# A change to a kernel

A Trainium2 kernel in raw Bass. Each change is traced through the code before it is run; then its result is given, and at the end why.

## The inputs

From the reference program:

~~~python
kernel_name = 'mk_conv_attn_hybrid_d4_conv_nchw512_r4_86cd5a'
~~~

The reference program's inputs, by name, type and shape:

~~~text
x: float32 [16, 128, 32, 32]
L0_conv_w_channel: float32 [1, 1, 5]
L0_conv_w_spatial: float32 [1, 2, 5, 5]
L0_conv_w_temporal: float32 [1, 1, 5]
L1_conv_w1: float32 [1, 3, 3, 3]
L1_conv_w2: float32 [1, 1, 3, 3]
L1_conv_fc1_w: float32 [8, 128]
L1_conv_fc2_w: float32 [128, 8]
L2_attn_Wq: float32 [128, 128]
L2_attn_Wk: float32 [128, 32]
L2_attn_Wv: float32 [128, 32]
L2_attn_Wo: float32 [128, 128]
L2_ffn_Wg: float32 [128, 8]
L2_ffn_bg: float32 [8]
L2_ffn_W1: float32 [8, 128, 512]
L2_ffn_b1: float32 [8, 512]
L2_ffn_W2: float32 [8, 256, 128]
L2_ffn_b2: float32 [8, 128]
L3_attn_wq_w: float32 [128, 128]
L3_attn_wq_b: float32 [128]
L3_attn_wk_w: float32 [128, 128]
L3_attn_wk_b: float32 [128]
L3_attn_wv_w: float32 [128, 128]
L3_attn_wv_b: float32 [128]
L3_attn_phazor_re: float32 [8, 16]
L3_attn_phazor_im: float32 [8, 16]
L3_attn_amplitude: float32 [8]
L3_attn_last_conv_re: float32 [8, 16, 16]
L3_attn_last_conv_im: float32 [8, 16, 16]
L3_ffn_Wg: float32 [128, 8]
L3_ffn_bg: float32 [8]
L3_ffn_W1: float32 [8, 128, 192]
L3_ffn_b1: float32 [8, 192]
L3_ffn_W2: float32 [8, 192, 128]
L3_ffn_b2: float32 [8, 128]
~~~

## The kernel

This version passes the check below. Parts that the changes do not touch are left out, as marked.

~~~python
from contextlib import ExitStack
import concourse.bass as bass
from concourse import mybir
F32 = mybir.dt.float32
BF16 = mybir.dt.bfloat16
U32 = mybir.dt.uint32
ALU = mybir.AluOpType
ACT = mybir.ActivationFunctionType
AX = mybir.AxisListType
P = 128
IMAGES = 16
C = 128
SIDE = 32
PX = SIDE * SIDE
TOK = IMAGES * PX
TILES = PX // P
HALF = 512
EPS_T = 1e-5
E = 8
def ds(at, n):
    return bass.ds(at, n)
def allocator(nc, ctx):
    def sb(name, shape, dt=F32):
        return ctx.enter_context(nc.sbuf_tensor(name, shape, dt))
    def ps(name, shape, dt=F32):
        return ctx.enter_context(nc.psum_tensor(name, shape, dt))
    def sem(name):
        return nc.alloc_semaphore(name)
    return sb, ps, sem
# ... lines 30 to 32 left out
TIME = 8
PER_STEP = IMAGES // TIME
TAPS = 5
EPS_G = 1e-5
CH_GROUP = 4
SQUEEZED = 8
def convolution_stage(nc, T, ident, dram):
    with ExitStack() as ctx:
        sb, ps, sem = allocator(nc, ctx)
        X = sb("a_x", [P, IMAGES * PX])
# ... lines 43 to 46 left out
        wide = T[:, TOK // 2:TOK // 2 + P * TAPS].rearrange("p (o k) -> p o k", k=TAPS)
# ... lines 48 to 61 left out
        rows = sb("a_rows", [2 * SIDE, IMAGES, SIDE + TAPS - 1])
        ones = sb("a_ones", [P, TAPS, P])
# ... lines 64 to 83 left out
        w1 = sb("a_w1", [P, 27])
        w2 = sb("a_w2", [P, 9])
# ... lines 86 to 96 left out
        map_dram = nc.dram_tensor("a_map", [2, IMAGES, PX], F32, kind="Internal").ap()
        x_in = [sem(f"a_x_in{t}") for t in range(TIME)]
        weights_in = sem("a_weights_in")
        const = sem("a_const")
        step = sem("a_step")
# ... lines 102 to 117 left out
        spread = sem("a_spread")
# ... lines 119 to 126 left out
        gated = sem("a_gated")
# ... lines 128 to 130 left out
        WEIGHTS = 7
        block = ctx.enter_context(nc.Block())
# ... lines 133 to 203 left out
            def link(ins):
                count[0] += 1
                ins.then_inc(step, 1)
                dve.wait_ge(step, count[0])
# ... lines 208 to 430 left out
HEADS = 8
KV = 2
GROUP = HEADS // KV
DK = 16
STACK = 6 * DK
SPLIT_Q = (0, 0, 1, 0, 1, 2)
SPLIT_K = (0, 1, 0, 2, 1, 0)
STEPS = KV * 2 * TILES
MAXES = GROUP * TILES
MAX_PER_STEP = 5
FINISH_FILLS = {"wo0": 0, "wo1": 1, "x20": 10, "x21": 11, "logits": 12}
PREPARE_FILLS = {"xt0": 2, "xt1": 3, "q0": 4, "q1": 5, "k0": 6, "k1": 7, "v": 8, "mt0": 30}
OWN_FILLS = {"mt1": 14}
USES = len(FINISH_FILLS) + len(PREPARE_FILLS) + len(OWN_FILLS)
def attention_stage(nc, T, xT_dram, gates, ident, dram):
    with ExitStack() as ctx:
        sb, ps, sem = allocator(nc, ctx)
# ... lines 448 to 465 left out
        rest = sb("b_rest", [P, 2, HALF])
# ... lines 467 to 485 left out
        w1 = sb("b_w1", [P, TILES])
        w2 = sb("b_w2", [P, TILES])
# ... lines 488 to 492 left out
        q_dram = nc.dram_tensor("b_q_parts", [2, 3, P, PX], BF16, kind="Internal").ap()
        k_dram = nc.dram_tensor("b_k_parts", [2, 3, KV * DK, PX], BF16, kind="Internal").ap()
        m_dram = nc.dram_tensor("b_m_parts", [2, 3, HEADS * PX], BF16, kind="Internal").ap()
        loaded = sem("b_loaded")
# ... lines 497 to 526 left out
        t_added = sem("b_t_added")
        xT_copied = sem("b_xT_copied")
        g_step = sem("b_g_step")
# ... lines 530 to 549 left out
        def positive(eng, s, value):
            if not (isinstance(value, int) and value <= 0):
                eng.wait_ge(s, value)
# ... lines 553 to 575 left out
        block = ctx.enter_context(nc.Block())
# ... lines 577 to 991 left out
BLOCKS = TOK // HALF
BT = HALF // P
def mixture_stage(nc, T, xT_dram, gates, ident, W1, b1, W2, b2, gated, out=None):
    hidden = W2.shape[1]
    if gated:
        n_units = E * hidden // P
        tiles_of = [[[(u // 2, (u % 2) * P, P)], [(u // 2, hidden + (u % 2) * P, P)]] for u in range(n_units)]
        pieces_of = [[(2 * e, 0, P), (2 * e + 1, 0, P)] for e in range(E)]
        rows_of = [[(u // 2, (u % 2) * P, P)] for u in range(n_units)]
        ring_h, ring_a = 2, 4
    else:
        n_units = E * hidden // P
        rest = hidden - P
        rows_of = []
        for pair in range(E // 2):
            a, b = 2 * pair, 2 * pair + 1
            rows_of += [[(a, 0, P)], [(b, 0, P)], [(a, P, rest), (b, P, rest)]]
        tiles_of = [[r] for r in rows_of]
        pieces_of = [[(3 * (e // 2) + e % 2, 0, P), (3 * (e // 2) + 2, (e % 2) * rest, rest)] for e in range(E)]
        ring_h, ring_a = 4, 6
    per_unit = 2 if gated else 1
    needs = [max(u for u, _, _ in pieces) for pieces in pieces_of]
    pre = "c" if gated else "e"
    with ExitStack() as ctx:
        sb, ps, sem = allocator(nc, ctx)
        w1 = sb(pre + "_w1", [P, n_units, per_unit, P])
        w2 = sb(pre + "_w2", [P, n_units, C])
        bias = sb(pre + "_bias", [P, n_units, per_unit])
        b2_in = sb(pre + "_b2_in", [3, E, C])
        b2_part = [sb(f"{pre}_b2_part{k}", [3, E, C], BF16) for k in range(3)]
        b2_rest = [sb(f"{pre}_b2_rest{k}", [3, E, C]) for k in range(2)]
        b2_rows = sb(pre + "_b2_rows", [3, E, C], BF16)
        ones = sb(pre + "_ones", [3, P], BF16)
        xb = sb(pre + "_xb", [P, 2, HALF])
        half_way = sb(pre + "_half_way", [P, 2, HALF])
        act_buf = sb(pre + "_act", [P, ring_a, HALF])
        total = sb(pre + "_total", [P, 2, HALF])
        turned = sb(pre + "_turned", [P, 2, HALF])
        ps_h = ps(pre + "_ps_h", [P, ring_h, per_unit, HALF])
        ps_y = ps(pre + "_ps_y", [P, 2, HALF])
        ps_t = ps(pre + "_ps_t", [P, HALF])
        w_in = sem(pre + "_w_in")
        one_set = sem(pre + "_one_set")
        b2_step = sem(pre + "_b2_step")
        x_in = [sem(f"{pre}_x_in{k}") for k in range(2)]
        x_used = sem(pre + "_x_used")
        h_ready = sem(pre + "_h_ready")
        half_done = sem(pre + "_half_done")
        a_ready = sem(pre + "_a_ready")
        y_ready = sem(pre + "_y_ready")
        y_added = sem(pre + "_y_added")
        turn_ready = sem(pre + "_turn_ready")
        turn_done = sem(pre + "_turn_done")
        out_sent = [sem(f"{pre}_out_sent{k}") for k in range(2)]
        n_loads = sum(len(t) for unit in tiles_of for t in unit) * 2 + sum(len(r) for r in rows_of) + 1
        def positive(eng, s, value):
            if not (isinstance(value, int) and value <= 0):
                eng.wait_ge(s, value)
        def blocks(eng, body):
            for k in range(2):
                body(0, k)
            with eng.Fori(1, IMAGES) as image:
                for k in range(2):
                    body(image, k)
        def number(image, k):
            return 2 * image + k
        def before(image, k):
            if k:
                return image, 0
            return None if isinstance(image, int) and image == 0 else (image - 1, 1)
        block = ctx.enter_context(nc.Block())
        @block.sync
        def _(sp):
            with nc.allow_non_contiguous_dma("biases, one hidden unit to a partition"):
                for u, tiles in enumerate(tiles_of):
                    for k, parts in enumerate(tiles):
                        at = 0
                        for e, first, count in parts:
                            sp.dma_start(w1[:, u, k, at:at + count], W1[e, :, first:first + count]).then_inc(w_in, 16)
                            sp.dma_start(bias[at:at + count, u, k:k + 1],
                                         b1[e, first:first + count].rearrange("(p a) -> p a", a=1)).then_inc(w_in, 16)
                            at += count
            for u, parts in enumerate(rows_of):
                at = 0
                for e, first, count in parts:
                    sp.dma_start(w2[at:at + count, u, :], W2[e, first:first + count, :]).then_inc(w_in, 16)
                    at += count
            sp.dma_start(b2_in[:], b2.rearrange("(a e) c -> a e c", a=1).broadcast_to([3, E, C])).then_inc(w_in, 16)
            def body(image, k):
                b = number(image, k)
                positive(sp, x_used, b - 1)
                sp.dma_start(xb[:, k], xT_dram[:, ds(b * HALF, HALF)]).then_inc(x_in[k], 16)
                if out is not None and before(image, k):
                    send(*before(image, k))
            def send(image, k):
                sp.wait_ge(turn_done, number(image, k) + 1)
                sp.dma_start(out.rearrange("i c y x -> c i (y x)")[:, ds(image, 1), k * HALF:(k + 1) * HALF],
                             turned[:, k].rearrange("c (a p) -> c a p", a=1)).then_inc(out_sent[k], 16)
# ... lines 1090 to 1095 left out
        def _(pool):
            pool.memset(ones[:], 1.0).then_inc(one_set, 1)
        @block.vector
        def _(dve):
            dve.wait_ge(w_in, 16 * n_loads)
            left = b2_in
            steps = 0
            for k in range(3):
                nc.vector.tensor_copy(b2_part[k][:], left[:]).then_inc(b2_step, 1)
                steps += 1
                dve.wait_ge(b2_step, steps)
                if k < 2:
                    nc.vector.tensor_tensor(b2_rest[k][:], left[:], b2_part[k][:], ALU.subtract).then_inc(b2_step, 1)
                    steps += 1
                    dve.wait_ge(b2_step, steps)
                    left = b2_rest[k]
            for k in range(3):
                if k == 0:
                    ins = nc.vector.tensor_scalar(b2_rows[:], b2_part[0][:], ident[0:3, 0:1], None, ALU.mult)
                else:
                    ins = nc.vector.scalar_tensor_tensor(b2_rows[:], b2_part[k][:], ident[0:3, k:k + 1],
                                                         b2_rows[:], ALU.mult, ALU.add)
                ins.then_inc(b2_step, 1)
                steps += 1
                dve.wait_ge(b2_step, steps)
            def multiply(b, u):
                at = b * n_units + u
                dve.wait_ge(half_done, at + 1)
                if not (isinstance(b, int) and b * E + u // 2 - 2 < 0):
                    dve.wait_ge(y_ready, b * E + u // 2 - 1)
                nc.vector.scalar_tensor_tensor(
                    act_buf[:, u % ring_a], ps_h[:, u % ring_h, 1], bias[:, u, 1:2], half_way[:, u % 2],
                    ALU.add, ALU.mult).then_inc(a_ready, 1)
            def add_expert(b, k, e):
                at = b * E + e
                dve.wait_ge(y_ready, at + 1)
                positive(dve, y_added, at)
                if e == 0 and out is not None:
                    positive(dve, turn_ready, b - 1)
                for j in range(BT):
                    tt = T[:, ds(b * HALF + j * P, P)]
                    own = total[:, k, j * P:(j + 1) * P]
                    last = nc.vector.scalar_tensor_tensor(
                        tt if e == E - 1 and out is None else own, ps_y[:, e % 2, j * P:(j + 1) * P],
                        gates[:, ds((b * BT + j) * E + e, 1)], tt if e == 0 else own, ALU.mult, ALU.add)
                last.then_inc(y_added, 1)
            def body(image, k):
                b = number(image, k)
                for e in range(E):
                    if gated:
                        multiply(b, 2 * e)
                        multiply(b, 2 * e + 1)
                    if e:
                        add_expert(b, k, e - 1)
                add_expert(b, k, E - 1)
            blocks(dve, body)
        @block.scalar
        def _(act):
            act.wait_ge(w_in, 16 * n_loads)
            def body(image, k):
                b = number(image, k)
                for u in range(n_units):
                    at = b * n_units + u
                    act.wait_ge(h_ready, at + 1)
                    if gated:
                        positive(act, a_ready, at - 1)
                        nc.scalar.activation(half_way[:, u % 2], ps_h[:, u % ring_h, 0], ACT.Silu,
                                             bias=bias[:, u, 0:1]).then_inc(half_done, 1)
                    else:
                        if u % 3 == 0 and not (isinstance(b, int) and b * (E // 2) + u // 3 < 2):
                            act.wait_ge(y_ready, b * E + 2 * (u // 3) - 2)
                        nc.scalar.activation(act_buf[:, u % ring_a], ps_h[:, u % ring_h, 0], ACT.Gelu,
                                             bias=bias[:, u, 0:1]).then_inc(a_ready, 1)
                    if out is not None and u == 5 and before(image, k):
                        turn_out(*before(image, k))
            def turn_out(image, k):
                act.wait_ge(turn_ready, number(image, k) + 1)
                positive(act, out_sent[k], 16 * image)
                nc.scalar.activation(turned[:, k], ps_t[:], ACT.Copy).then_inc(turn_done, 1)
            blocks(act, body)
            if out is not None:
                turn_out(IMAGES - 1, 1)
        @block.tensor
        def _(pe):
            pe.wait_ge(w_in, 16 * n_loads)
            pe.wait_ge(one_set, 1)
            pe.wait_ge(b2_step, 8)
            def unit(b, k, u):
                at = b * n_units + u
                positive(pe, a_ready, at - ring_h + 1)
                for t in range(per_unit):
                    last = nc.tensor.matmul(ps_h[:, u % ring_h, t], w1[:, u, t], xb[:, k], start=True, stop=True)
                last.then_inc(h_ready, 1)
            def expert(b, e):
                at = b * E + e
                positive(pe, y_added, at - 1)
                pe.wait_ge(a_ready, b * n_units + needs[e] + 1)
                for n, (u, first, rows) in enumerate(pieces_of[e]):
                    for j in range(BT):
                        nc.tensor.matmul(
                            ps_y[:, e % 2, j * P:(j + 1) * P],
                            act_buf[first:first + rows, u % ring_a, j * P:(j + 1) * P],
                            w2[first:first + rows, u], start=(n == 0 and j == 0), stop=False,
                            skip_group_check=True)
                nc.tensor.matmul(ps_y[:, e % 2], ones[:], b2_rows[:, e:e + 1].broadcast_to([3, BT, C]),
                                 start=False, stop=True, skip_group_check=True).then_inc(y_ready, 1)
            def turn(image, k):
                b = number(image, k)
                pe.wait_ge(y_added, b * E + E)
                positive(pe, turn_done, b)
                for j in range(BT):
                    last = nc.tensor.transpose(ps_t[:, j * P:(j + 1) * P], total[:, k, j * P:(j + 1) * P], ident[:])
                last.then_inc(turn_ready, 1)
            def body(image, k):
                b = number(image, k)
                pe.wait_ge(x_in[k], 16 * (image + 1))
                waiting = []
                for u in range(n_units):
                    unit(b, k, u)
                    if u == n_units - 1:
                        pe.wait_ge(h_ready, b * n_units + n_units)
                        pe.sem_inc(x_used, 1)
                    for e in list(waiting):
                        if u >= needs[e] + (2 if gated else 1):
                            expert(b, e)
                            waiting.remove(e)
                    waiting += [e for e in range(E) if needs[e] == u]
                    if out is not None and u == 4 and before(image, k):
                        turn(*before(image, k))
                for e in waiting:
                    expert(b, e)
            blocks(pe, body)
            if out is not None:
                turn(IMAGES - 1, 1)
HD = 8
DH = 16
GH = 4
CHUNKS = 4
TABLE_STEPS = 123
ROW_STEPS = 9
# ... lines 1236 to 1238 left out
STATES = 14
MIX_COLS = 3 * P
def decay_stage(nc, T, xT_dram, gates, ident, dram):
    with ExitStack() as ctx:
        sb, ps, sem = allocator(nc, ctx)
        w_in = [sb(f"d_w_in{k}", [P, C]) for k in range(3)]
# ... lines 1245 to 1247 left out
        ones = sb("d_ones", [P, P])
        own = sb("d_own", [P, 2 * GH])
# ... lines 1250 to 1267 left out
        lag = sb("d_lag", [P, P], mybir.dt.int32)
# ... lines 1269 to 1276 left out
        bias_in = sb("d_bias_in", [3, MIX_COLS])
# ... lines 1278 to 1314 left out
        w1 = sb("d_w1", [P, TILES])
        w2 = sb("d_w2", [P, TILES])
# ... lines 1317 to 1323 left out
        ps_t = ps("d_ps_t", [P, HALF])
        loaded = sem("d_loaded")
        const = sem("d_const")
        step = sem("d_step")
        passed = sem("d_passed")
        set_up = sem("d_set_up")
# ... lines 1330 to 1353 left out
        t_added = sem("d_t_added")
        xT_sent = sem("d_xT_sent")
        g_step = sem("d_g_step")
        gap_exp = sem("d_gap_exp")
        N_LOADS = 20
        def positive(eng, s, value):
            if not (isinstance(value, int) and value <= 0):
                eng.wait_ge(s, value)
# ... lines 1362 to 1399 left out
        block = ctx.enter_context(nc.Block())
# ... lines 1401 to 1423 left out
            def body(n):
                if parts_of(n)[0]:
                    sp.wait_ge(x_free, use(n, "x21") + 1)
                    sp.dma_start(xT_dram[:, ds((n - 1) * PX, PX)], xT[1][:]).then_inc(xT_sent, 16)
# ... lines 1428 to 1505 left out
            def link(ins):
                count[0] += 1
                ins.then_inc(step, 1)
                dve.wait_ge(step, count[0])
# ... lines 1510 to 1888 left out
def conv_attention_mixtures(nc, dram, out):
    with ExitStack() as ctx:
        sb, _, sem = allocator(nc, ctx)
        T = sb("tokens", [P, TOK])
        gates = sb("gates", [P, TILES * IMAGES * E])
        ident = sb("ident", [P, P])
        xT_dram = nc.dram_tensor("normalised_t", (P, TOK), F32, kind="Internal").ap()
# ... lines 1896 to 1911 left out
_INS = ["x", "L0_conv_w_channel", "L0_conv_w_spatial", "L0_conv_w_temporal", "L1_conv_w1", "L1_conv_w2",
# ... lines 1913 to 1917 left out
_OUTS = [((IMAGES, C, SIDE, SIDE), "float32")]
def kernel(**inputs):
# ... lines 1920 to 1925 left out
    for name in _INS:
        a = _np.ascontiguousarray(inputs[name])
        arrays[f"in_{name}_dram"] = a
        dram[name] = nc.dram_tensor(f"in_{name}_dram", a.shape, _mybir.dt.from_np(a.dtype), kind="ExternalInput").ap()
    for i, (shape, dtype) in enumerate(_OUTS):
        dt = _mybir.dt.from_np(_np.dtype(dtype))
        outs.append(nc.dram_tensor(f"out_{i}_dram", shape, dt, kind="ExternalOutput").ap())
# ... lines 1933 to 1937 left out
~~~

## The check

Each version is built for the chip and then run in the instruction-level simulator with its race detector on. The run must end, and the outputs must be finite and agree with the reference within bounds. A version can fail by a data race, a semaphore race, a deadlock, NaN or inf, wrong values, a read of memory that it has not written, or a refusal by the build. The simulator fills memory that was never written with NaN and refuses most reads of bytes that still belong to an earlier tile.

## Change 1, to the kernel above

~~~diff
--- before.py
+++ after.py
@@ -20,12 +20,17 @@
 def ds(at, n):
     return bass.ds(at, n)
 def allocator(nc, ctx):
+    semaphores = []
     def sb(name, shape, dt=F32):
         return ctx.enter_context(nc.sbuf_tensor(name, shape, dt))
     def ps(name, shape, dt=F32):
         return ctx.enter_context(nc.psum_tensor(name, shape, dt))
     def sem(name):
-        return nc.alloc_semaphore(name)
+        semaphores.append(nc.alloc_semaphore(name))
+        return semaphores[-1]
+    def set_back():
+        nc.clear_and_free_semaphores(semaphores)
+    ctx.callback(set_back)
     return sb, ps, sem
 def wait_apart(eng, s, value, passed):
     eng.wait_ge(s, value)
@@ -991,102 +996,175 @@
             images(pe, body)
 BLOCKS = TOK // HALF
 BT = HALF // P
+F32R = mybir.dt.float32r
+SET_UP = {True: 3 + E + 4, False: 3 + 2 * E + 4}
+G_ROWS = 3 * E
 def mixture_stage(nc, T, xT_dram, gates, ident, W1, b1, W2, b2, gated, out=None):
     hidden = W2.shape[1]
+    rest = hidden - P
     if gated:
-        n_units = E * hidden // P
-        tiles_of = [[[(u // 2, (u % 2) * P, P)], [(u // 2, hidden + (u % 2) * P, P)]] for u in range(n_units)]
-        pieces_of = [[(2 * e, 0, P), (2 * e + 1, 0, P)] for e in range(E)]
-        rows_of = [[(u // 2, (u % 2) * P, P)] for u in range(n_units)]
-        ring_h, ring_a = 2, 4
+        sets, set_units, per_unit, units_of_gate = E, 2, 2, 2
+        ring_h, ring_a, lag = 2, 8, 4
     else:
-        n_units = E * hidden // P
-        rest = hidden - P
-        rows_of = []
-        for pair in range(E // 2):
-            a, b = 2 * pair, 2 * pair + 1
-            rows_of += [[(a, 0, P)], [(b, 0, P)], [(a, P, rest), (b, P, rest)]]
-        tiles_of = [[r] for r in rows_of]
-        pieces_of = [[(3 * (e // 2) + e % 2, 0, P), (3 * (e // 2) + 2, (e % 2) * rest, rest)] for e in range(E)]
-        ring_h, ring_a = 4, 6
-    per_unit = 2 if gated else 1
-    needs = [max(u for u, _, _ in pieces) for pieces in pieces_of]
+        sets, set_units, per_unit, units_of_gate = E // 2, 3, 1, 1
+        ring_h, ring_a, lag = 4, 6, 5
+    n_units = sets * set_units
+    n_bias = n_units * per_unit
+    n_gates = n_units // units_of_gate
+    TURN_AT, GATES_AT, NEXT_X_AT = lag + 1, lag + 4, n_units - 3
+    HIGH_DELAY = 2 if gated else 1
     pre = "c" if gated else "e"
+    RING, STAGING = 4, 2
     with ExitStack() as ctx:
         sb, ps, sem = allocator(nc, ctx)
-        w1 = sb(pre + "_w1", [P, n_units, per_unit, P])
-        w2 = sb(pre + "_w2", [P, n_units, C])
-        bias = sb(pre + "_bias", [P, n_units, per_unit])
-        b2_in = sb(pre + "_b2_in", [3, E, C])
-        b2_part = [sb(f"{pre}_b2_part{k}", [3, E, C], BF16) for k in range(3)]
-        b2_rest = [sb(f"{pre}_b2_rest{k}", [3, E, C]) for k in range(2)]
-        b2_rows = sb(pre + "_b2_rows", [3, E, C], BF16)
-        ones = sb(pre + "_ones", [3, P], BF16)
+        w1_in = sb(pre + "_w1_in", [P, STAGING, set_units, per_unit, P])
+        w2_in = sb(pre + "_w2_in", [P, STAGING, set_units, C])
+        w1_hi, w1_lo = [sb(f"{pre}_w1_{part}", [P, n_units, per_unit, P], F32R) for part in ("hi", "lo")]
+        w2_hi, w2_lo = [sb(f"{pre}_w2_{part}", [P, n_units, C], F32R) for part in ("hi", "lo")]
+        bias_in = sb(pre + "_bias_in", [n_bias, P])
+        bias = sb(pre + "_bias", [P, n_bias])
+        b2_in = sb(pre + "_b2_in", [G_ROWS, C])
+        b2_hi = sb(pre + "_b2_hi", [G_ROWS, C], F32R)
+        b2_lo = sb(pre + "_b2_lo", [G_ROWS, C], F32R)
+        b2_own = sb(pre + "_b2_own", [G_ROWS, C], F32R)
+        b2_rows = sb(pre + "_b2_rows", [G_ROWS, C], F32R)
+        is_rows = sb(pre + "_is_rows", [G_ROWS, 3])
+        not_rows = sb(pre + "_not_rows", [G_ROWS, 3])
+        own_expert = sb(pre + "_own_expert", [G_ROWS, E])
+        spread = sb(pre + "_spread", [G_ROWS, n_gates, P], F32R)
         xb = sb(pre + "_xb", [P, 2, HALF])
-        half_way = sb(pre + "_half_way", [P, 2, HALF])
-        act_buf = sb(pre + "_act", [P, ring_a, HALF])
+        x_hi = sb(pre + "_x_hi", [P, 2, HALF], F32R)
+        x_lo = sb(pre + "_x_lo", [P, 2, HALF], F32R)
+        g_laid = sb(pre + "_g_laid", [P, BT, 3, E])
+        g_hi = sb(pre + "_g_hi", [G_ROWS, HALF], F32R)
+        g_lo = sb(pre + "_g_lo", [G_ROWS, HALF], F32R)
+        g_own = sb(pre + "_g_own", [G_ROWS, HALF], F32R)
+        g_rows = sb(pre + "_g_rows", [G_ROWS, 2, HALF], F32R)
+        half_way = sb(pre + "_half_way", [P, 2, HALF]) if gated else None
+        act_buf = sb(pre + "_act", [P, RING, HALF])
+        act_hi = sb(pre + "_act_hi", [P, ring_a, HALF], F32R)
+        act_lo = sb(pre + "_act_lo", [P, ring_a, HALF], F32R)
         total = sb(pre + "_total", [P, 2, HALF])
-        turned = sb(pre + "_turned", [P, 2, HALF])
+        t_copy = sb(pre + "_t_copy", [P, 2, HALF]) if out is not None else None
         ps_h = ps(pre + "_ps_h", [P, ring_h, per_unit, HALF])
+        ps_g = ps(pre + "_ps_g", [P, 2, HALF])
         ps_y = ps(pre + "_ps_y", [P, 2, HALF])
-        ps_t = ps(pre + "_ps_t", [P, HALF])
-        w_in = sem(pre + "_w_in")
-        one_set = sem(pre + "_one_set")
-        b2_step = sem(pre + "_b2_step")
+        w_in = [sem(f"{pre}_w_in{k}") for k in range(STAGING)]
+        w_hi_done = sem(pre + "_w_hi_done")
+        w_lo_done = sem(pre + "_w_lo_done")
+        bias_loaded = sem(pre + "_bias_loaded")
+        bias_turned = sem(pre + "_bias_turned")
+        bias_ready = sem(pre + "_bias_ready")
+        b2_loaded = sem(pre + "_b2_loaded")
+        set_up = sem(pre + "_set_up")
         x_in = [sem(f"{pre}_x_in{k}") for k in range(2)]
-        x_used = sem(pre + "_x_used")
+        x_hi_done = sem(pre + "_x_hi_done")
+        x_lo_done = sem(pre + "_x_lo_done")
+        g_laid_done = sem(pre + "_g_laid_done")
+        g_turned = sem(pre + "_g_turned")
+        g_step = sem(pre + "_g_step")
+        g_ready = sem(pre + "_g_ready")
         h_ready = sem(pre + "_h_ready")
         half_done = sem(pre + "_half_done")
         a_ready = sem(pre + "_a_ready")
+        weighed = sem(pre + "_weighed")
+        hi_done = sem(pre + "_hi_done")
+        lo_done = sem(pre + "_lo_done")
+        y_used = sem(pre + "_y_used")
         y_ready = sem(pre + "_y_ready")
-        y_added = sem(pre + "_y_added")
-        turn_ready = sem(pre + "_turn_ready")
-        turn_done = sem(pre + "_turn_done")
+        y_copied = sem(pre + "_y_copied")
+        y_turned = sem(pre + "_y_turned")
+        t_added = sem(pre + "_t_added")
+        t_copied = sem(pre + "_t_copied")
         out_sent = [sem(f"{pre}_out_sent{k}") for k in range(2)]
-        n_loads = sum(len(t) for unit in tiles_of for t in unit) * 2 + sum(len(r) for r in rows_of) + 1
         def positive(eng, s, value):
             if not (isinstance(value, int) and value <= 0):
                 eng.wait_ge(s, value)
         def blocks(eng, body):
             for k in range(2):
                 body(0, k)
-            with eng.Fori(1, IMAGES) as image:
+            with eng.Fori(1, IMAGES - 1) as image:
                 for k in range(2):
                     body(image, k)
+            for k in range(2):
+                body(IMAGES - 1, k)
         def number(image, k):
             return 2 * image + k
         def before(image, k):
             if k:
                 return image, 0
             return None if isinstance(image, int) and image == 0 else (image - 1, 1)
+        def after(image, k):
+            if k == 0:
+                return image, 1
+            return None if isinstance(image, int) and image == IMAGES - 1 else (image + 1, 0)
+        def late(image, k, u, delay, step):
+            if u >= delay:
+                step(image, k, u - delay)
+            elif before(image, k):
+                step(*before(image, k), n_units + u - delay)
+        def tail(delay, step):
+            for u in range(n_units - delay, n_units):
+                step(IMAGES - 1, 1, u)
+        def bias_column(u, t):
+            at = 4 * (u // 2) + 2 * t + u % 2 if gated else u
+            return slice(at, at + 1)
+        def high_part(eng, copy, image, k, u):
+            at = number(image, k) * n_units + u
+            positive(eng, y_used, at - ring_a + 1)
+            eng.wait_ge(weighed, at + 1)
+            copy(act_hi[:, u % ring_a], act_buf[:, u % RING]).then_inc(hi_done, 1)
         block = ctx.enter_context(nc.Block())
+        loads = 3 if gated else 5
+        bias_loads = 1 if gated else E
         @block.sync
         def _(sp):
-            with nc.allow_non_contiguous_dma("biases, one hidden unit to a partition"):
-                for u, tiles in enumerate(tiles_of):
-                    for k, parts in enumerate(tiles):
-                        at = 0
-                        for e, first, count in parts:
-                            sp.dma_start(w1[:, u, k, at:at + count], W1[e, :, first:first + count]).then_inc(w_in, 16)
-                            sp.dma_start(bias[at:at + count, u, k:k + 1],
-                                         b1[e, first:first + count].rearrange("(p a) -> p a", a=1)).then_inc(w_in, 16)
-                            at += count
-            for u, parts in enumerate(rows_of):
-                at = 0
-                for e, first, count in parts:
-                    sp.dma_start(w2[at:at + count, u, :], W2[e, first:first + count, :]).then_inc(w_in, 16)
-                    at += count
-            sp.dma_start(b2_in[:], b2.rearrange("(a e) c -> a e c", a=1).broadcast_to([3, E, C])).then_inc(w_in, 16)
+            def load_x(image, k):
+                b = number(image, k)
+                positive(sp, x_lo_done, b - 1)
+                sp.dma_start(xb[:, k], xT_dram[:, ds(b * HALF, HALF)]).then_inc(x_in[k], 16)
+            def load_set(s):
+                k = s % STAGING
+                positive(sp, w_lo_done, s - STAGING + 1)
+                if gated:
+                    for t in range(2):
+                        sp.dma_start(w1_in[:, k, :, t], W1[s][:, t * hidden:(t + 1) * hidden].rearrange(
+                            "p (u m) -> p u m", u=2)).then_inc(w_in[k], 16)
+                    sp.dma_start(w2_in[:, k], W2[s].rearrange("(u p) c -> p u c", p=P)).then_inc(w_in[k], 16)
+                    return
+                e = 2 * s
+                sp.dma_start(w1_in[:, k, 0:2, 0], W1[e:e + 2, :, 0:P].rearrange("k p m -> p k m")
+                             ).then_inc(w_in[k], 16)
+                sp.dma_start(w1_in[:, k, 2, 0].rearrange("p (k m) -> p k m", k=2),
+                             W1[e:e + 2, :, P:hidden].rearrange("k p m -> p k m")).then_inc(w_in[k], 16)
+                sp.dma_start(w2_in[:, k, 0:2], W2[e:e + 2, 0:P].rearrange("k p c -> p k c")).then_inc(w_in[k], 16)
+                for i in range(2):
+                    sp.dma_start(w2_in[i * rest:(i + 1) * rest, k, 2], W2[e + i, P:hidden]).then_inc(w_in[k], 16)
+            def send(image, k):
+                sp.wait_ge(y_copied, number(image, k) + 1)
+                sp.dma_start(out.rearrange("i c y x -> c i (y x)")[:, ds(image, 1), k * HALF:(k + 1) * HALF],
+                             total[:, k].rearrange("c (a p) -> c a p", a=1)).then_inc(out_sent[k], 16)
             def body(image, k):
-                b = number(image, k)
-                positive(sp, x_used, b - 1)
-                sp.dma_start(xb[:, k], xT_dram[:, ds(b * HALF, HALF)]).then_inc(x_in[k], 16)
+                if not (isinstance(image, int) and image == 0):
+                    load_x(image, k)
                 if out is not None and before(image, k):
                     send(*before(image, k))
-            def send(image, k):
-                sp.wait_ge(turn_done, number(image, k) + 1)
-                sp.dma_start(out.rearrange("i c y x -> c i (y x)")[:, ds(image, 1), k * HALF:(k + 1) * HALF],
-                             turned[:, k].rearrange("c (a p) -> c a p", a=1)).then_inc(out_sent[k], 16)
+            load_set(0)
+            load_x(0, 0)
+            if gated:
+                sp.dma_start(bias_in[:], b1.rearrange("e (t m) -> (e t) m", m=P)).then_inc(bias_loaded, 16)
+            else:
+                for pair in range(sets):
+                    e, at = 2 * pair, 3 * pair
+                    sp.dma_start(bias_in[at:at + 2], b1[e:e + 2, 0:P]).then_inc(bias_loaded, 16)
+                    sp.dma_start(bias_in[at + 2:at + 3].rearrange("a (k h) -> a k h", k=2),
+                                 b1[e:e + 2, P:hidden].rearrange("(a k) h -> a k h", a=1)).then_inc(bias_loaded, 16)
+            for third in range(3):
+                sp.dma_start(b2_in[third * E:(third + 1) * E], b2).then_inc(b2_loaded, 16)
+            load_set(1)
+            load_x(0, 1)
+            for s in range(2, sets):
+                load_set(s)
             blocks(sp, body)
             if out is not None:
                 send(IMAGES - 1, 1)
@@ -1094,138 +1172,264 @@
                     sp.wait_ge(out_sent[k], 16 * IMAGES)
         @block.gpsimd
         def _(pool):
-            pool.memset(ones[:], 1.0).then_inc(one_set, 1)
-        @block.vector
-        def _(dve):
-            dve.wait_ge(w_in, 16 * n_loads)
-            left = b2_in
-            steps = 0
-            for k in range(3):
-                nc.vector.tensor_copy(b2_part[k][:], left[:]).then_inc(b2_step, 1)
-                steps += 1
-                dve.wait_ge(b2_step, steps)
-                if k < 2:
-                    nc.vector.tensor_tensor(b2_rest[k][:], left[:], b2_part[k][:], ALU.subtract).then_inc(b2_step, 1)
-                    steps += 1
-                    dve.wait_ge(b2_step, steps)
-                    left = b2_rest[k]
-            for k in range(3):
-                if k == 0:
-                    ins = nc.vector.tensor_scalar(b2_rows[:], b2_part[0][:], ident[0:3, 0:1], None, ALU.mult)
-                else:
-                    ins = nc.vector.scalar_tensor_tensor(b2_rows[:], b2_part[k][:], ident[0:3, k:k + 1],
-                                                         b2_rows[:], ALU.mult, ALU.add)
-                ins.then_inc(b2_step, 1)
-                steps += 1
-                dve.wait_ge(b2_step, steps)
-            def multiply(b, u):
-                at = b * n_units + u
-                dve.wait_ge(half_done, at + 1)
-                if not (isinstance(b, int) and b * E + u // 2 - 2 < 0):
-                    dve.wait_ge(y_ready, b * E + u // 2 - 1)
-                nc.vector.scalar_tensor_tensor(
-                    act_buf[:, u % ring_a], ps_h[:, u % ring_h, 1], bias[:, u, 1:2], half_way[:, u % 2],
-                    ALU.add, ALU.mult).then_inc(a_ready, 1)
-            def add_expert(b, k, e):
-                at = b * E + e
-                dve.wait_ge(y_ready, at + 1)
-                positive(dve, y_added, at)
-                if e == 0 and out is not None:
-                    positive(dve, turn_ready, b - 1)
-                for j in range(BT):
-                    tt = T[:, ds(b * HALF + j * P, P)]
-                    own = total[:, k, j * P:(j + 1) * P]
-                    last = nc.vector.scalar_tensor_tensor(
-                        tt if e == E - 1 and out is None else own, ps_y[:, e % 2, j * P:(j + 1) * P],
-                        gates[:, ds((b * BT + j) * E + e, 1)], tt if e == 0 else own, ALU.mult, ALU.add)
-                last.then_inc(y_added, 1)
-            def body(image, k):
-                b = number(image, k)
-                for e in range(E):
-                    if gated:
-                        multiply(b, 2 * e)
-                        multiply(b, 2 * e + 1)
-                    if e:
-                        add_expert(b, k, e - 1)
-                add_expert(b, k, E - 1)
-            blocks(dve, body)
-        @block.scalar
-        def _(act):
-            act.wait_ge(w_in, 16 * n_loads)
             def body(image, k):
                 b = number(image, k)
                 for u in range(n_units):
+                    pool.wait_ge(hi_done, b * n_units + u + 1)
+                    nc.gpsimd.tensor_tensor(act_lo[:, u % ring_a], act_buf[:, u % RING], act_hi[:, u % ring_a],
+                                            ALU.subtract).then_inc(lo_done, 1)
+            blocks(pool, body)
+        @block.vector
+        def _(dve):
+            steps = [0]
+            def link(ins):
+                steps[0] += 1
+                ins.then_inc(set_up, 1)
+                dve.wait_ge(set_up, steps[0])
+            def set_rest(s):
+                units = slice(s * set_units, (s + 1) * set_units)
+                dve.wait_ge(w_hi_done, s + 1)
+                nc.vector.tensor_tensor(w2_lo[:, units], w2_in[:, s % STAGING], w2_hi[:, units], ALU.subtract)
+                nc.vector.tensor_tensor(
+                    w1_lo[:, units].rearrange("p u t m -> p (u t m)"),
+                    w1_in[:, s % STAGING].rearrange("p u t m -> p (u t m)"),
+                    w1_hi[:, units].rearrange("p u t m -> p (u t m)"), ALU.subtract).then_inc(w_lo_done, 1)
+            def make_rows():
+                link(nc.vector.tensor_reduce(is_rows[:], ident[0:G_ROWS, 0:G_ROWS].rearrange(
+                    "p (k e) -> p k e", e=E), AX.X, ALU.add))
+                link(nc.vector.tensor_scalar(not_rows[:], is_rows[:], -1.0, 1.0, ALU.mult, ALU.add))
+                link(nc.vector.tensor_tensor(own_expert[:], ident[0:G_ROWS, 0:E], ident[0:G_ROWS, E:2 * E], ALU.add))
+                def wide(e, n):
+                    return own_expert[:, e:e + 1].broadcast_to([G_ROWS, n])
+                if gated:
+                    for e in range(E):
+                        link(nc.vector.tensor_copy(spread[:, e], wide(e, P)))
+                else:
+                    for u in range(n_units):
+                        pair, i = u // 3, u % 3
+                        if i < 2:
+                            link(nc.vector.tensor_copy(spread[:, u], wide(2 * pair + i, P)))
+                        else:
+                            for part in range(2):
+                                link(nc.vector.tensor_copy(spread[:, u, part * rest:(part + 1) * rest],
+                                                           wide(2 * pair + part, rest)))
+                dve.wait_ge(b2_loaded, 48)
+                link(nc.vector.tensor_copy(b2_hi[:], b2_in[:]))
+                link(nc.vector.tensor_tensor(b2_lo[:], b2_in[:], b2_hi[:], ALU.subtract))
+                link(nc.vector.tensor_scalar(b2_own[:], b2_hi[:], not_rows[:, 2:3], None, ALU.mult))
+                link(nc.vector.scalar_tensor_tensor(b2_rows[:], b2_lo[:], is_rows[:, 2:3], b2_own[:],
+                                                    ALU.mult, ALU.add))
+            def lay_gates(image, k):
+                b = number(image, k)
+                positive(dve, g_turned, b)
+                nc.vector.tensor_copy(
+                    g_laid[:], gates[:, ds(b * BT * E, BT * E)].rearrange("p (j a e) -> p j a e", j=BT, a=1
+                                                                          ).broadcast_to([P, BT, 3, E])
+                ).then_inc(g_laid_done, 1)
+            def split_gates(image, k):
+                b = number(image, k)
+                dve.wait_ge(g_turned, b + 1)
+                nc.vector.tensor_copy(g_hi[:], ps_y[0:G_ROWS, k]).then_inc(g_step, 1)
+                dve.wait_ge(g_step, 4 * b + 1)
+                nc.vector.tensor_tensor(g_lo[:], ps_y[0:G_ROWS, k], g_hi[:], ALU.subtract).then_inc(g_step, 1)
+                nc.vector.tensor_scalar(g_own[:], g_hi[:], not_rows[:, 1:2], None, ALU.mult).then_inc(g_step, 1)
+                dve.wait_ge(g_step, 4 * b + 3)
+                positive(dve, y_ready, b - 1)
+                nc.vector.scalar_tensor_tensor(g_rows[:, k], g_lo[:], is_rows[:, 1:2], g_own[:], ALU.mult, ALU.add
+                                               ).then_inc(g_step, 1)
+            def split_x(image, k):
+                dve.wait_ge(x_hi_done, number(image, k) + 1)
+                nc.vector.tensor_tensor(x_lo[:, k], xb[:, k], x_hi[:, k], ALU.subtract).then_inc(x_lo_done, 1)
+            def multiply(image, k, u):
+                at = number(image, k) * n_units + u
+                dve.wait_ge(half_done, at + 1)
+                positive(dve, lo_done, at - RING + 1)
+                nc.vector.scalar_tensor_tensor(
+                    act_buf[:, u % RING], ps_h[:, u % ring_h, 1], bias[:, bias_column(u, 1)],
+                    half_way[:, u % 2], ALU.add, ALU.mult).then_inc(a_ready, 1)
+            def weigh(image, k, u):
+                b = number(image, k)
+                dve.wait_ge(a_ready, b * n_units + u + 1)
+                dve.wait_ge(g_ready, b * n_gates + u // units_of_gate + 1)
+                nc.vector.tensor_tensor(act_buf[:, u % RING], act_buf[:, u % RING],
+                                        ps_g[:, (u // units_of_gate) % 2], ALU.mult).then_inc(weighed, 1)
+            def add_block(image, k):
+                b = number(image, k)
+                dve.wait_ge(y_turned, b + 1)
+                t = T[:, ds(b * HALF, HALF)]
+                nc.vector.tensor_tensor(t, t, ps_y[:, k], ALU.add).then_inc(t_added, 1)
+            def high(image, k, u):
+                high_part(dve, nc.vector.tensor_copy, image, k, u)
+            def body(image, k):
+                first = isinstance(image, int) and image == 0 and k == 0
+                for u in range(n_units):
+                    if first and u % set_units == 0 and u // set_units + 2 < sets:
+                        set_rest(u // set_units + 2)
+                    if gated:
+                        multiply(image, k, u)
+                        late(image, k, u, 1, weigh)
+                    else:
+                        weigh(image, k, u)
+                        late(image, k, u, HIGH_DELAY, high)
+                    if u == NEXT_X_AT + 1 and after(image, k):
+                        split_x(*after(image, k))
+                    if u == TURN_AT and out is None and before(image, k):
+                        add_block(*before(image, k))
+                    if u == GATES_AT - 1 and after(image, k):
+                        lay_gates(*after(image, k))
+                    if u == GATES_AT and after(image, k):
+                        split_gates(*after(image, k))
+            lay_gates(0, 0)
+            make_rows()
+            set_rest(0)
+            assert steps[0] == SET_UP[gated], steps
+            split_x(0, 0)
+            split_gates(0, 0)
+            set_rest(1)
+            dve.wait_ge(bias_ready, 1)
+            blocks(dve, body)
+            if gated:
+                tail(1, weigh)
+            else:
+                tail(HIGH_DELAY, high)
+            if out is None:
+                add_block(IMAGES - 1, 1)
+        @block.scalar
+        def _(act):
+            def set_high(s):
+                units = slice(s * set_units, (s + 1) * set_units)
+                act.wait_ge(w_in[s % STAGING], 16 * loads * (s // STAGING + 1))
+                nc.scalar.activation(w2_hi[:, units], w2_in[:, s % STAGING], ACT.Copy)
+                nc.scalar.activation(w1_hi[:, units].rearrange("p u t m -> p (u t m)"),
+                                     w1_in[:, s % STAGING].rearrange("p u t m -> p (u t m)"), ACT.Copy
+                                     ).then_inc(w_hi_done, 1)
+            def high_x(image, k):
+                b = number(image, k)
+                act.wait_ge(x_in[k], 16 * (image + 1))
+                positive(act, h_ready, (b - 1) * n_units)
+                nc.scalar.activation(x_hi[:, k], xb[:, k], ACT.Copy).then_inc(x_hi_done, 1)
+            def copy_tokens(image, k):
+                b = number(image, k)
+                positive(act, y_ready, b - 1)
+                nc.scalar.activation(t_copy[:, k], T[:, ds(b * HALF, HALF)], ACT.Copy).then_inc(t_copied, 1)
+            def copy_sums(image, k):
+                act.wait_ge(y_ready, number(image, k) + 1)
+                if out is not None:
+                    positive(act, out_sent[k], 16 * image)
+                else:
+                    positive(act, y_turned, number(image, k) - 1)
+                nc.scalar.activation(total[:, k], ps_y[:, k], ACT.Copy).then_inc(y_copied, 1)
+            def high(image, k, u):
+                high_part(act, nc.scalar.copy, image, k, u)
+            def body(image, k):
+                b = number(image, k)
+                first = isinstance(image, int) and image == 0 and k == 0
+                for u in range(n_units):
                     at = b * n_units + u
+                    if first and u % set_units == 0 and u // set_units + 2 < sets:
+                        set_high(u // set_units + 2)
                     act.wait_ge(h_ready, at + 1)
                     if gated:
                         positive(act, a_ready, at - 1)
                         nc.scalar.activation(half_way[:, u % 2], ps_h[:, u % ring_h, 0], ACT.Silu,
-                                             bias=bias[:, u, 0:1]).then_inc(half_done, 1)
+                                             bias=bias[:, bias_column(u, 0)]).then_inc(half_done, 1)
+                        late(image, k, u, HIGH_DELAY, high)
                     else:
-                        if u % 3 == 0 and not (isinstance(b, int) and b * (E // 2) + u // 3 < 2):
-                            act.wait_ge(y_ready, b * E + 2 * (u // 3) - 2)
-                        nc.scalar.activation(act_buf[:, u % ring_a], ps_h[:, u % ring_h, 0], ACT.Gelu,
-                                             bias=bias[:, u, 0:1]).then_inc(a_ready, 1)
-                    if out is not None and u == 5 and before(image, k):
-                        turn_out(*before(image, k))
-            def turn_out(image, k):
-                act.wait_ge(turn_ready, number(image, k) + 1)
-                positive(act, out_sent[k], 16 * image)
-                nc.scalar.activation(turned[:, k], ps_t[:], ACT.Copy).then_inc(turn_done, 1)
+                        positive(act, lo_done, at - RING + 1)
+                        nc.scalar.activation(act_buf[:, u % RING], ps_h[:, u % ring_h, 0], ACT.Gelu,
+                                             bias=bias[:, bias_column(u, 0)]).then_inc(a_ready, 1)
+                        if u == lag + 1:
+                            copy_tokens(image, k)
+                    if u == NEXT_X_AT and after(image, k):
+                        high_x(*after(image, k))
+                    if u == lag and before(image, k):
+                        copy_sums(*before(image, k))
+            set_high(0)
+            high_x(0, 0)
+            set_high(1)
+            act.wait_ge(bias_turned, 1)
+            nc.scalar.activation(bias[:], ps_y[:, 1, 0:n_bias], ACT.Copy).then_inc(bias_ready, 1)
+            act.wait_ge(bias_ready, 1)
             blocks(act, body)
-            if out is not None:
-                turn_out(IMAGES - 1, 1)
+            if gated:
+                tail(HIGH_DELAY, high)
+            copy_sums(IMAGES - 1, 1)
         @block.tensor
         def _(pe):
-            pe.wait_ge(w_in, 16 * n_loads)
-            pe.wait_ge(one_set, 1)
-            pe.wait_ge(b2_step, 8)
-            def unit(b, k, u):
-                at = b * n_units + u
+            mm = nc.tensor.matmul
+            def turn_gates(image, k):
+                b = number(image, k)
+                pe.wait_ge(g_laid_done, b + 1)
+                if out is None:
+                    positive(pe, t_added, b - 1)
+                else:
+                    positive(pe, y_copied, b - 1)
+                for j in range(BT):
+                    last = nc.tensor.transpose(ps_y[0:G_ROWS, k, j * P:(j + 1) * P],
+                                               g_laid[:, j].rearrange("p a e -> p (a e)"), ident[:])
+                last.then_inc(g_turned, 1)
+            def spread_gates(image, k, g):
+                at = number(image, k) * n_gates + g
+                if g == 0:
+                    pe.wait_ge(g_step, 4 * number(image, k) + 4)
+                positive(pe, weighed, (at - 1) * units_of_gate)
+                mm(ps_g[:, g % 2], spread[:, g], g_rows[:, k], start=True, stop=True).then_inc(g_ready, 1)
+            def unit(image, k, u):
+                at = number(image, k) * n_units + u
                 positive(pe, a_ready, at - ring_h + 1)
+                h = ps_h[:, u % ring_h]
                 for t in range(per_unit):
-                    last = nc.tensor.matmul(ps_h[:, u % ring_h, t], w1[:, u, t], xb[:, k], start=True, stop=True)
+                    mm(h[:, t], w1_hi[:, u, t], x_hi[:, k], start=True, stop=False)
+                    mm(h[:, t], w1_hi[:, u, t], x_lo[:, k], start=False, stop=False)
+                    last = mm(h[:, t], w1_lo[:, u, t], x_hi[:, k], start=False, stop=True)
                 last.then_inc(h_ready, 1)
-            def expert(b, e):
-                at = b * E + e
-                positive(pe, y_added, at - 1)
-                pe.wait_ge(a_ready, b * n_units + needs[e] + 1)
-                for n, (u, first, rows) in enumerate(pieces_of[e]):
-                    for j in range(BT):
-                        nc.tensor.matmul(
-                            ps_y[:, e % 2, j * P:(j + 1) * P],
-                            act_buf[first:first + rows, u % ring_a, j * P:(j + 1) * P],
-                            w2[first:first + rows, u], start=(n == 0 and j == 0), stop=False,
-                            skip_group_check=True)
-                nc.tensor.matmul(ps_y[:, e % 2], ones[:], b2_rows[:, e:e + 1].broadcast_to([3, BT, C]),
-                                 start=False, stop=True, skip_group_check=True).then_inc(y_ready, 1)
+            def second(image, k, u):
+                b = number(image, k)
+                pe.wait_ge(lo_done, b * n_units + u + 1)
+                y, s = ps_y[:, k], u % ring_a
+                if u == 0:
+                    pe.wait_ge(g_step, 4 * b + 4)
+                mm(y, w2_hi[:, u], act_hi[:, s], start=(u == 0), stop=False, skip_group_check=True)
+                mm(y, w2_hi[:, u], act_lo[:, s], start=False, stop=False, skip_group_check=True)
+                mm(y, w2_lo[:, u], act_hi[:, s], start=False, stop=False, skip_group_check=True
+                   ).then_inc(y_used, 1)
+                if u == n_units - 1:
+                    if out is not None:
+                        pe.wait_ge(t_copied, b + 1)
+                        for j in range(BT):
+                            mm(y[:, j * P:(j + 1) * P], t_copy[:, k, j * P:(j + 1) * P], ident[:],
+                               start=False, stop=False, skip_group_check=True)
+                    mm(y, b2_rows[:], g_rows[:, k], start=False, stop=True, skip_group_check=True
+                       ).then_inc(y_ready, 1)
             def turn(image, k):
-                b = number(image, k)
-                pe.wait_ge(y_added, b * E + E)
-                positive(pe, turn_done, b)
+                pe.wait_ge(y_copied, number(image, k) + 1)
                 for j in range(BT):
-                    last = nc.tensor.transpose(ps_t[:, j * P:(j + 1) * P], total[:, k, j * P:(j + 1) * P], ident[:])
-                last.then_inc(turn_ready, 1)
+                    last = nc.tensor.transpose(ps_y[:, k, j * P:(j + 1) * P], total[:, k, j * P:(j + 1) * P], ident[:])
+                last.then_inc(y_turned, 1)
             def body(image, k):
-                b = number(image, k)
-                pe.wait_ge(x_in[k], 16 * (image + 1))
-                waiting = []
+                first = isinstance(image, int) and image == 0 and k == 0
+                pe.wait_ge(x_lo_done, number(image, k) + 1)
                 for u in range(n_units):
-                    unit(b, k, u)
-                    if u == n_units - 1:
-                        pe.wait_ge(h_ready, b * n_units + n_units)
-                        pe.sem_inc(x_used, 1)
-                    for e in list(waiting):
-                        if u >= needs[e] + (2 if gated else 1):
-                            expert(b, e)
-                            waiting.remove(e)
-                    waiting += [e for e in range(E) if needs[e] == u]
-                    if out is not None and u == 4 and before(image, k):
+                    if first and u % set_units == 0:
+                        pe.wait_ge(w_lo_done, u // set_units + 1)
+                    unit(image, k, u)
+                    if gated and u % 2 == 0:
+                        spread_gates(image, k, u // 2)
+                    if not gated:
+                        spread_gates(image, k, u)
+                    late(image, k, u, lag, second)
+                    if u == TURN_AT and out is None and before(image, k):
                         turn(*before(image, k))
-                for e in waiting:
-                    expert(b, e)
+                    if u == GATES_AT and after(image, k):
+                        turn_gates(*after(image, k))
+            turn_gates(0, 0)
+            pe.wait_ge(bias_loaded, 16 * bias_loads)
+            nc.tensor.transpose(ps_y[:, 1, 0:n_bias], bias_in[:], ident[0:n_bias, 0:n_bias]).then_inc(bias_turned, 1)
+            pe.wait_ge(bias_ready, 1)
+            pe.wait_ge(set_up, SET_UP[gated])
             blocks(pe, body)
-            if out is not None:
+            tail(lag, second)
+            if out is None:
                 turn(IMAGES - 1, 1)
 HD = 8
 DH = 16
~~~

### Trace

1. The diff, in order.
- `allocator`: `sem` now records each semaphore, and `ctx.callback(set_back)` clears and frees them when the stage's stack closes. This touches every stage.
- Constants: `F32R`, `SET_UP`, `G_ROWS` = 24.
- `mixture_stage` geometry. Gated: 8 sets of 2 units, n_units 16, ring_h 2, ring_a 8, lag 4. Other: 4 sets of 3, n_units 12, ring_h 4, ring_a 6, lag 5.
- Buffers: hi/lo float32r pairs for w1, w2, x, act and gates, plus `ps_g`; `ps_t` goes.
- Semaphores: `w_in[2]`, `g_step`, `weighed`, `hi_done`, `lo_done`, `y_used` and others.
- SP: staged weight loads; the output is sent from `total`.
- Pool: low parts. DVE: rows, gates, weighing. ACT: high parts, copies. PE: three products per matmul, gates folded into activations, output channel-major.

2. Space, gated, bytes per partition. w1_in 4096, w2_in 2048, w1 hi/lo 32768, w2 hi/lo 16384, bias_in and bias 640, five b2 tiles 2560, small rows 56, spread 4096, xb/x_hi/x_lo 12288, g_laid 384, g_hi/lo/own 6144, g_rows 4096, half_way 4096, act_buf 8192, act_hi/lo 32768, total 4096. The sum is 134712. Tokens, gates and ident add 65536 + 4096 + 512 = 70144, giving 204856. About 208 KiB is usable, so about 8,000 bytes remain. PSUM: ps_h 4 banks, ps_g 2, ps_y 2, exactly 8 in both variants.

3. Load shapes. Gated: `w1_in[:, k, :, t]` is [128,2,128], as is the source; 3 loads per set. Other, with hidden 192 and rest 64: two w1 loads, one w2 pair, two w2 halves, 5 in all. Bias loads are 1, and 2×4 = 8 = E. `bias_column` = 4(u//2)+2t+u%2 matches rows `(e t)` of b1. Counts agree.

4. Setup counts. Links in `make_rows`: 3 + 8 + 4 = 15 gated; otherwise 3 + (8 + 4·2) + 4 = 23. Both equal `SET_UP`, which PE awaits.

5. Algebra. `is_rows[p,k]` is one for p//8 == k. `g_rows` becomes [hi, lo, hi]. `own_expert` is zero in the last third, so spread gives hi+lo. `b2_rows` is [hi, hi, lo], giving hi·hi + lo·hi + hi·lo. Every b2, gate and spread row is written before its read. `y` is w2.T @ act, channels by tokens; `turn` transposes it back for T, while the output variant adds `t_copy.T` through ident. The orientation is right.

6. Are the float32r operands legal? Each float32r matmul pairs two float32r tiles, and their writers are ACT, DVE or Pool instructions with a float32r output. `t_copy` with `ident` is float32 on both sides. GpSimd touches only `act_*`, all SBUF. Each DVE instruction has at most one PSUM input: `ps_y` with g_hi or with T, `ps_g` with act_buf, `ps_h` with half_way. The size of float32r's rounding is not given by the Trainium skill; the split tolerates an ordinary rounding on write.

7. Start-up, could it cycle? SP: set 0, x0, bias, b2, set 1, x1, then set 2 on `w_lo_done` ≥ 1. DVE reaches `set_rest(0)` after `b2_loaded` 48, and it needs `w_hi_done` 1, from `set_high(0)` on 48 (gated) or 80. `split_gates(0,0)` needs `g_turned` 1, PE's first work. PE transposes the bias into ps_y bank 1, ACT copies it, and all three consumers wait on `bias_ready`. In block 0, `set_high(2)` at u=0 needs set 2, hence `set_rest(0)`, already behind. Set 7 needs `w_lo_done` 6, from `set_rest(5)` at u=6; ACT asks for it at u=10. No cycle.

8. Gated middle trip, global unit n. PE unit n waits for the multiply of n−2. ACT Silu n waits for h n, and for half_way's reader n−2. DVE multiply n waits for the Silu and `lo_done` of n−4. Weigh n−1 needs g_ready from an earlier PE trip. ACT high n−2 needs weigh n−2 (DVE trip n−1) and y_used through n−10. Second n−4 waits for Pool's low part n−4, fed by ACT at trip n−2. All dependencies point backwards.
Reuse: act_buf slot n%4 is released by `lo_done`, which follows weigh and high. act_hi slot n%8 is released by `y_used` ≥ n−7, which counts unit n−8; act_lo inherits this through hi_done.

9. ps_y sharing. Gates for b go in by `turn_gates`; both PSUM reads end before `g_step` 4b+4, and `second` at u=0 waits for that. `y_ready` leads to `copy_sums`, then `turn`, then `add_block`. `turn_gates(b+2)` waits `t_added` ≥ b+1, or `y_copied` ≥ b+1 with an output. Bank order holds. The first product has start=True over all 128 partitions, so stale written-bits do not matter.

10. Slow steps, gated block b. PE completes b−1 at u=3, ACT copies at u=4, PE turns at u=5, DVE adds at u=5 and lays gates at u=7; PE turns gates at u=8 and DVE splits at u=8. The split's wait `y_ready` ≥ b is met from u=3. Other variant: completion u=4, copy u=5, tokens u=6, gates 8/9, x 9/10; all predecessors are earlier.

11. Gate scratch on DVE. g_hi is read after wait 4b+1, and g_own and g_lo after 4b+3. The next block's g_lo write follows its own 4(b+1)+1, which implies the former 4b+4. g_rows waits for y_ready b−1, so both readers of block b−2 have finished.

12. x buffers. xb reload waits for x_lo_done b−1; x_hi overwrite waits for h_ready of block b−2; x_lo follows x_hi_done. x_in[k] never has two transfers in flight. With an output, `load_x(b+1)` follows `send(b−1)`, met at ACT u=5, before the need at u=9.

13. Other variant rings. Gelu n waits for lo n−4, whose high part is DVE trip n−3. Spread n needs weigh n−2. PE unit n needs Gelu n−4, the ring of 4. DVE high n−1 needs y_used through n−7, and PE is already further on.

14. Ends. Loop over images 1..14, then image 15 with Python integers, so `after` gives None at block 31. Tails: weigh 1 and high 2 (gated), high 1 (other), second 4 or 5, then copy_sums, and turn/add when no output. Pool covers every unit. total's reuse: out_sent 16·image, or y_turned b−1.

15. Omitted inc on the first of two instructions, as `w2_hi` then `w1_hi`. The Trainium skill describes ACT and DVE queues as strict FIFO, and the inc is on the later engine instruction.

16. The clear. `set_back` is registered first, so it runs last, after the Block has closed. Is it ordered before the next stage's increments of reused numbers? No barrier is printed after it, and whether the call or the Block's entry supplies one is unseen. In the mixture, every DMA semaphore has been awaited by then. `conv_attention_mixtures` is partly left out, as are the tails of the other stages. This remains open, with no printed line proving a fault.

17. Weighing. No data race, cycle, illegal operand or overflow follows from the printed lines. The riskiest new access is the gate transpose into ps_y beside the sums, closed by `positive(pe, t_added, b - 1)` and `pe.wait_ge(g_step, 4 * b + 4)`. The forecast is a pass, with the main doubt on the semaphore clear between stages and a smaller one on float32r rounding.

Verdict before the run: it passes the check (chance of passing: 64 in 100).

### Result

The version failed with a semaphore race.

~~~text
SemaphoreRace: SP (I-945) increments semaphore 101:b_loaded from 0 to 16 but is not ordered after Pool (I-941), which cleared it: on hardware the increment may land before that and be discarded.
~~~

## Trying a fix

Step 16 found it: `set_back` leaves Pool's clear (I-941) unordered before the next stage. SP (I-945) increments reused semaphore 101, `b_loaded`, from 0 to 16. A barrier across all engines belongs after the clear in the shared `allocator`, where it covers every stage.

~~~diff
--- before.py
+++ after.py
@@ -31,4 +31,5 @@
     def set_back():
         nc.clear_and_free_semaphores(semaphores)
+        nc.all_engine_barrier()
     ctx.callback(set_back)
     return sb, ps, sem
~~~

Every engine now passes a barrier that Pool reaches only after its clear, so SP cannot start the load that raises `b_loaded` before it. No tile or kernel semaphore is added. What remains is whether a later stage ends with an increment its clear is not ordered after, or whether the mixture's arithmetic and rings, which this run never reached, hide a second fault. The printed waits speak against both, so a pass is likelier. Chance of passing: 83 in 100.

The patched version passed the check.

The pass confirms that order after the clear was what the check missed, and the check finds no later fault; the patched version was not run on a chip. The barrier cures the fault and leaves the change's arithmetic and buffers alone. It gives up any overlap between Pool's clear and the next stage's first work. The outermost `allocator` call gets one too, though no stage follows it. A barrier at each stage's start could serve instead.

## Why change 1 failed

The deciding rule comes from the message: an increment of a reused semaphore has to be ordered after its clear. The Trainium skill's architecture overview explains why program text alone does not order them: engines run in parallel and synchronise only through semaphores. The old allocator never cleared or freed, so this race had no place.

A chip could be harmed too: if the increment lands before the clear and is discarded, `b_loaded` stays short and its waiters likely hang (not run).

The trace in hindsight. Step 16 asked the right question about "the next stage's increments of reused numbers", then left it open. It allowed that the call or the Block's entry might supply a barrier, which no printed line shows and the run refuted. Its remark that "every DMA semaphore has been awaited by then" concerns increments before the clear, while the danger lies after it. Step 17 ranked the clear above the float32r doubt, yet still forecast a pass.

Step 15 is not at fault: the patched version keeps those lines and passes. The byte sum of step 2 and the setup counts of step 4 recount correctly.

To carry over. When a change starts clearing and freeing semaphores between stages, look for an order from the clear to the first increment by every other engine that may use a reused number. Waits that precede the clear do not give it.
